# Modulated attention, gated recurrence, routed experts and a recurrent network over tokens

A Trainium2 kernel in raw Bass, and a series of changes to it. Each change is traced through the code, then its result is given.

The kernel runs four phases, `attention`, `recurrence`, `experts` and `shared_and_rnn`, each with one program per engine and its own SBUF and PSUM tensors. Attention works in rounds -3 to 16 that process several batches at different stages. Beside them the sync and gpsimd engines load 40 pieces of expert weights, split each into a high and a low part in `wparts`, and store both to the DRAM tensor `halves`. Later phases read `halves`, update `XT` in place, and finish with a recurrent network of 256 steps interleaved with the shared feed-forward network over 16-token chunks. Explicit semaphores with counted waits order all engines and DMAs.

## The inputs

The reference program's inputs, by name, type and shape:

~~~text
x: float32 [16, 256, 256]
cond_1024: float32 [16, 256]
L0_cond_position: float32 [256, 4, 2]
L0_cond_mod_w: float32 [256, 768]
L0_cond_mod_b: float32 [768]
L0_cond_w_qkv: float32 [256, 768]
L0_cond_w_out: float32 [256, 256]
L0_cond_q_norm_w: float32 [16]
L0_cond_k_norm_w: float32 [16]
L1_cond_W_f: float32 [256, 256]
L1_cond_b_f: float32 [256]
L1_cond_W_i: float32 [256, 256]
L1_cond_b_i: float32 [256]
L1_cond_W_h: float32 [256, 256]
L1_cond_b_h: float32 [256]
L2_cond_gate_w: float32 [768, 4]
L2_cond_gate_b: float32 [4]
L2_cond_time_w: float32 [256, 8]
L2_cond_time_b: float32 [8]
L2_cond_ew1: float32 [4, 256, 1024]
L2_cond_eb1: float32 [4, 1024]
L2_cond_ew2: float32 [4, 1024, 256]
L2_cond_eb2: float32 [4, 256]
L2_cond_sw1: float32 [256, 1024]
L2_cond_sb1: float32 [1024]
L2_cond_sw2: float32 [1024, 256]
L2_cond_sb2: float32 [256]
L3_cond_Wx: float32 [256, 256]
L3_cond_Wh: float32 [256, 256]
L3_cond_b: float32 [256]
~~~

## The kernel

This version passes the check below. Parts that the changes do not touch are left out, as marked.

~~~python
import concourse.bass as bass
from concourse import mybir
from contextlib import ExitStack
P = 128
B, T, D = 16, 256, 256
DC = D // P
TC = T // P
HEADS, HD = 16, 16
HP = HEADS // 2
SLOT = 64
NE, F = 4, 1024
FC = F // P
ROT = HD // 2
SEG = [(0, T // 3), (T // 3, 2 * (T // 3)), (2 * (T // 3), T)]
SMALL = [("mod_b", 6), ("b_f", 2), ("b_i", 2), ("b_h", 2), ("eb1", NE * FC), ("sb1", FC), ("eb2", NE * DC),
         ("sb2", DC), ("rnn_b", DC), ("cond", DC * B), ("qk_w", 2 * HD), ("gate_b", NE), ("time_b", 2 * NE),
         ("gate_w", 3 * DC * NE), ("time_w", DC * 2 * NE), ("pos", TC * ROT), ("rnn_b_row", D)]
SMALL_AT, SMALL_W = {}, 0
for _name, _width in SMALL:
    SMALL_AT[_name] = SMALL_W
    SMALL_W += _width
def later(b):
    return not isinstance(b, int) or b > 0
PRIMED = 1
class Steps:
    def __init__(self, eng, sem, base=0):
        self.eng, self.sem, self.base, self.n, self.last = eng, sem, base, 0, None
    def op(self, ins, sem=None, value=None):
        if sem is None:
            self.n += 1
# ... lines 31 to 33 left out
    def fence(self):
        self.eng.wait_ge(*self.last)
    def link(self, ins, sem=None, value=None):
        self.op(ins, sem, value)
        self.fence()
FILLS = [("scores", 0, 0), ("scores_max", 0, 1), ("scores", 1, 0), ("scores_max", 1, 1), ("scores", 2, 0), ("qk_rows", 2, 1),
# ... lines 40 to 43 left out
PLACE = {f[:2]: n for n, f in enumerate(FILLS)}
ROT_BANKS = 3
QUADS = HEADS // 4
def bank_of(kind, j=0):
    return PLACE[kind, j] % ROT_BANKS
def fills_in(r, k, end=None):
    return sum(1 for n, f in enumerate(FILLS[:end]) if n % ROT_BANKS == k and 0 <= r + f[2] < B)
def fills_before(r, kind, j=0):
    n = PLACE[kind, j]
    return sum(fills_in(q, n % ROT_BANKS) for q in range(-3, r)) + fills_in(r, n % ROT_BANKS, n)
def build(nc, x_tok, x_dm, small_in, mod_w, w_qkv, w_out, w_fih, ew1, ew2, sw1, sw2, wx, wh, out):
    fp32, fp32r = mybir.dt.float32, mybir.dt.float32r
    ALU, ACT, AX = mybir.AluOpType, mybir.ActivationFunctionType, mybir.AxisListType
    hold = ExitStack()
    def sb(stack, name, shape, dt=fp32):
        return stack.enter_context(nc.sbuf_tensor(name, shape, dt))
    def ps(stack, name, shape):
        return stack.enter_context(nc.psum_tensor(name, shape, fp32))
    def sem(stack, name):
        return stack.enter_context(nc.semaphore(name))
    with hold:
        XT = sb(hold, "XT", [P, DC, B, T])
# ... lines 66 to 71 left out
        halves = nc.dram_tensor("weight_halves", (NE + 1, 2, P, 2, DC * F), fp32).ap()
        def vec(name, a=None, z=None):
            at = SMALL_AT[name]
            width = dict(SMALL)[name]
            return small[:, at + (a or 0):at + (width if z is None else z)]
# ... lines 77 to 83 left out
def attention(nc, env):
# ... lines 85 to 89 left out
    with st:
# ... lines 91 to 116 left out
        QT = sb(st, "QT", [P, 2, HP, T], fp32r)
        KT = sb(st, "KT", [P, 2, HP, T], fp32r)
# ... lines 119 to 152 left out
        def piece(n):
            e, w, q = n // 8, n // 4 % 2, n % 4
            if w == 0:
                src = env["ew1"][e] if e < NE else env["sw1"]
                src = src[(q // 2) * P:(q // 2 + 1) * P, (q % 2) * PIECE:(q % 2 + 1) * PIECE]
            else:
                src = env["ew2"][e] if e < NE else env["sw2"]
                src = src[2 * q * P:2 * (q + 1) * P].rearrange("(c p) d -> p c d", p=P)
            return src, env["halves"][e, w, :, :, q * PIECE:(q + 1) * PIECE]
        def load_piece(sp, n):
            sp.wait_ge(pieces_split, n - 1) if n >= 2 else sp.wait_ge(mod_mm, 1)
            dst = raw_piece[n % 2]
            if n // 4 % 2:
                dst = dst.rearrange("p (c d) -> p c d", c=2)
            sp.dma_start(dst, piece(n)[0]).then_inc(pieces_in[n % 2], 16)
        def store_piece(sp, n):
            sp.wait_ge(pieces_split, n + 1)
            sp.dma_start(piece(n)[1], wparts[:, n % 2]).then_inc(env["pieces_out"][n % 2], 16)
        def split_piece(pool, n):
            pool.wait_ge(pieces_in[n % 2], 16 * (n // 2 + 1))
            if n >= 2:
                pool.wait_ge(env["pieces_out"][n % 2], 16 * (n // 2))
            nc.gpsimd.tensor_copy(wparts[:, n % 2, 0].bitcast(fp32r), raw_piece[n % 2]).then_inc(piece_hi, 1)
            pool.wait_ge(piece_hi, n + 1)
            nc.gpsimd.tensor_tensor(wparts[:, n % 2, 1].bitcast(fp32r), raw_piece[n % 2], wparts[:, n % 2, 0], ALU.subtract)\
                .then_inc(pieces_split, 1)
        def pieces_to(r):
            return max(0, 2 * (r + 1) + min(r + 1, 6))
        assert pieces_to(B) == PIECES
        qk_groups = qkraw[:].rearrange("p t (g e) -> p (t g) e", e=HD)
        ROUNDS = range(-3, B + 1)
        def has(r, ahead):
            return 0 <= r + ahead < B
        def await_full(eng, r, kind, j=0):
            eng.wait_ge(full[bank_of(kind, j)], fills_before(r, kind, j) + 1)
        def await_read(eng, r, kind, j=0):
            eng.wait_ge(free[bank_of(kind, j)], fills_before(r, kind, j) + 1)
        def evacuate_qk(eng, copy, r, par, i):
            dst = (QT, KT)[i % 2]
            await_full(eng, r, "qk_rows", i)
            k = bank_of("qk_rows", i)
            copy(dst[:, par, 4 * (i // 2):4 * (i // 2) + 4].rearrange("p h t -> p (h t)"),
                 pR[k][:].rearrange("p s n -> p (s n)")).then_inc(free[k], 1)
        block = st.enter_context(nc.Block())
        @block.sync
        def _(sp):
            x_view = env["x_tok"].rearrange("b (c p) d -> p b c d", p=P)
            sp.dma_start(small[:, :], env["small_in"]).then_inc(small_in_s, 16)
            sp.dma_start(xn[:, 0:4], x_view[:, 0:4]).then_inc(x_in[0], 16)
            sp.dma_start(modw[:], env["mod_w"].rearrange("(c p) n -> p c n", p=P)).then_inc(modw_in, 16)
            sp.dma_start(wqkv[:], env["w_qkv"].rearrange("(c p) n -> p c n", p=P)).then_inc(w_in, 16)
            for q in range(1, 4):
                sp.dma_start(xn[:, 4 * q:4 * q + 4], x_view[:, 4 * q:4 * q + 4]).then_inc(x_in[q], 16)
            sp.dma_start(wout[:], env["w_out"].rearrange("(c p) n -> p c n", p=P)).then_inc(xT_in, 16)
            for c in range(DC):
                sp.dma_start(XT[:, c], env["x_dm"][c * P:(c + 1) * P]).then_inc(xT_in, 16)
            later = env["later_loaded"]
            sp.dma_start(env["wfih_sb"][:], env["w_fih"].rearrange("(c p) n -> p c n", p=P)).then_inc(later, 16)
            def one(r, par):
                if has(r, 1):
                    sp.wait_ge(mrows_read, r + 2)
                    for s in range(2):
                        row = SLOT * s + 3 * HD
                        sp.dma_start(QT[row:row + 1, 1 - par].bitcast(fp32), mT[s * HP:(s + 1) * HP, :].bitcast(fp32))\
                            .then_inc(max_moved, 16)
                for n in range(pieces_to(r - 1), pieces_to(r)):
                    store_piece(sp, n)
                    if n + 2 < PIECES:
                        load_piece(sp, n + 2)
            for n in range(2):
                load_piece(sp, n)
            for r in ROUNDS:
                one(r, r % 2)
            sp.wait_ge(max_moved, 32 * B)
            for q in range(2):
                sp.wait_ge(env["pieces_out"][q], 16 * (PIECES // 2))
        @block.gpsimd
        def _(pool):
            s = Steps(pool, pool_step)
            s.link(nc.gpsimd.memset(ident[:], 0.0))
            s.op(nc.gpsimd.affine_select(out=ident[:], in_=ident[:], compare_op=ALU.not_equal, fill=1.0, base=0,
                                         pattern=[[-1, P]], channel_multiplier=1))
            s.op(nc.gpsimd.memset(vp[:], 1.0))
            s.op(nc.gpsimd.memset(eps8[:], 1e-8))
            s.op(nc.gpsimd.memset(eps6[:], 1e-6))
            s.link(nc.gpsimd.memset(slots32, 0.0))
            nc.gpsimd.memset(slots32[:, :, 1, :, 3 * HD:3 * HD + 1], 1.0).then_inc(pool_ready, 1)
            pool.wait_ge(pool_ready, 1)
            def one(r, par):
                if has(r, 2):
                    low_parts(r + 2)
                for n in range(pieces_to(r - 1), pieces_to(r)):
                    split_piece(pool, n)
                if has(r, 3):
                    rotate(r + 3)
            def rotate(b):
                s = Steps(pool, pool_step, 6 + 3 * b)
                pool.wait_ge(y_ready, b + 1)
                if b > 0:
                    pool.wait_ge(slots_act, 3 * b)
                    pool.wait_ge(slots_pool, b)
                for q in range(2):
                    s.op(nc.gpsimd.tensor_tensor(
                        yb[:, :, :, :, q::2].rearrange("p t q h j -> p (t q) h j"),
                        y[:, :, :, :, 1 - q:ROT:2].rearrange("p t q h j -> p (t q) h j"),
                        ropeB[:, :, :, :, q].rearrange("p t q j -> p (t q) j").unsqueeze(2)
                        .broadcast_to([P, 2 * TC, HEADS, ROT // 2]), ALU.mult))
                s.link(nc.gpsimd.tensor_tensor(
                    ya[:].rearrange("p t q h e -> p (t q) h e"), y[:].rearrange("p t q h e -> p (t q) h e"),
                    ropeA[:].rearrange("p t q e -> p (t q) e").unsqueeze(2).broadcast_to([P, 2 * TC, HEADS, HD]), ALU.mult))
                yav = ya[:, :, :, :, 0:ROT].rearrange("p t q h j -> p (t q) h j")
                nc.gpsimd.tensor_tensor(yav, yav, yb[:].rearrange("p t q h j -> p (t q) h j"), ALU.add).then_inc(ya_ready, 1)
                assert s.n == 3, s.n
            def low_parts(b):
                pool.wait_ge(hi_ready, b + 1)
                nc.gpsimd.tensor_tensor(slots[:, :, 0, :, HD:2 * HD], ya[:, :, 0], slots32[:, :, 0, :, 0:HD], ALU.subtract).then_inc(half_low, 1)
                nc.gpsimd.tensor_tensor(slots[:, :, 1, :, 2 * HD:3 * HD], ya[:, :, 1], slots32[:, :, 1, :, 0:HD], ALU.subtract)\
                    .then_inc(slots_pool, 1)
            for r in ROUNDS:
                one(r, r % 2)
        @block.scalar
        def _(act):
# ... lines 275 to 295 left out
            def save_raw(r):
# ... lines 297 to 299 left out
                k = bank_of("qk_raw")
                nc.scalar.copy(qkraw[:], pR[k][:]).then_inc(free[k], 1)
            def squares(r):
                await_read(act, r, "qk_raw")
# ... lines 304 to 322 left out
            def more_high_parts():
                nc.scalar.copy(slots[:, :, 0, :, 2 * HD:3 * HD], ya[:, :, 0]).then_inc(slots_act, 1)
                nc.scalar.copy(slots[:, :, 1, :, HD:2 * HD], ya[:, :, 1]).then_inc(slots_act, 2)
            def save(r, quad):
                act.wait_ge(pv_done, QUADS * r + quad + 1)
                nc.scalar.copy(oraw[:, quad], pO[:, 0:T]).then_inc(oraw_ready, 1)
            def max_row(r):
                act.wait_ge(mrows_done, r + 2)
                if r + 1 > 0:
                    act.wait_ge(max_moved, 32 * (r + 1))
                nc.scalar.copy(mT[:, :], pO[0:HEADS, T:2 * T]).then_inc(mrows_read, 1)
            def exponential(r, j):
                await_full(act, r, "scores", j)
# ... lines 336 to 340 left out
            def one(r, par):
                if has(r, 0):
                    exponential(r, 0)
                    exponential(r, 1)
                if has(r, -1):
                    save(r - 1, QUADS - 1)
                if has(r, 0):
                    exponential(r, 2)
                if has(r, 1):
                    copy_v(r + 1, 1 - par)
                if has(r, 0):
                    exponential(r, 3)
                if has(r, 3):
                    modulate(r + 3)
                if has(r, 1):
                    evacuate_qk(act, nc.scalar.copy, r, 1 - par, 3)
                if has(r, 0):
                    save(r, 0)
                    exponential(r, 4)
                if has(r, 2):
                    high_parts(r)
                if has(r, 0):
                    exponential(r, 5)
                if has(r, 2):
                    more_high_parts()
                if has(r, 0):
                    save(r, 1)
                if has(r, 3):
                    save_raw(r)
                if has(r, -1):
                    await_full(act, r, "out_rows")
                    k = bank_of("out_rows")
                    nc.scalar.copy(oT[:].rearrange("p c t -> p (c t)"), pR[k][:, 0]).then_inc(free[k], 1)
                if has(r, 0):
                    save(r, 2)
                if has(r, 3):
                    squares(r)
                if has(r, 0):
                    exponential(r, 6)
                if has(r, 1):
                    max_row(r)
                if has(r, 3):
                    root(r + 3)
                if has(r, 2):
                    evacuate_qk(act, nc.scalar.copy, r, par, 1)
                if has(r, 0):
                    exponential(r, 7)
# ... lines 388 to 390 left out
        def _(dve):
            s = Steps(dve, dve_step)
            def inverse_root(s, dst, v, tmp):
# ... lines 394 to 396 left out
                for _ in range(3):
# ... lines 398 to 400 left out
                    s.link(nc.vector.scalar_tensor_tensor(out=dst, in0=tmp, scalar=1.5, in1=dst, op0=ALU.add, op1=ALU.mult))
            def token_norms(a, z):
                n0, n1 = a * TC, z * TC
                for n in range(n0, n1):
                    s.op(nc.vector.bn_stats(stats[:, n], xn[:, n // TC, n % TC]))
                s.fence()
                for n in range(n0, n1):
                    s.op(nc.vector.bn_aggr(mv[:, n], stats[:, n]))
                s.fence()
                v = mv[:, n0:n1, 1]
                s.link(nc.vector.tensor_scalar(v, v, 1e-6, None, ALU.add))
                for _ in inverse_root(s, rstd[:, n0:n1], v, nmr[:, n0:n1]):
                    pass
                s.link(nc.vector.scalar_tensor_tensor(out=nmr[:, n0:n1], in0=mv[:, n0:n1, 0], scalar=-1.0, in1=rstd[:, n0:n1],
                                                      op0=ALU.mult, op1=ALU.mult))
            dve.wait_ge(small_in_s, 16)
            dve.wait_ge(sig_ready, 1)
            nc.vector.tensor_tensor(silu[:].rearrange("p c b -> p (c b)"), sig[:].rearrange("p c b -> p (c b)"),
                                    vec("cond"), ALU.mult).then_inc(silu_ready, 1)
            dve.wait_ge(x_in[0], 16)
            token_norms(0, 4)
            def normalise(b):
                if later(b):
                    dve.wait_ge(x_rows, b)
                for t in range(TC):
                    n = TC * b + t
                    nc.vector.tensor_scalar(xh[:, t], xn[:, bass.ds(b, 1), t].rearrange("p o d -> p (o d)"),
                                            rstd[:, bass.ds(n, 1)], nmr[:, bass.ds(n, 1)], ALU.mult, ALU.add).then_inc(xh_ready, 1)
# ... lines 429 to 449 left out
            ROOT = 4
            def maxima(r, j):
                await_full(dve, r, "scores_max", j)
                k = bank_of("scores_max", j)
                nc.vector.reduce_max(mx[:, :, 2 * j:2 * j + 2].rearrange("p t s -> p s t"),
                                     pR[k][:].rearrange("p s (t k) -> p s t k", t=TC), AX.X).then_inc(free[k], 1)
            def negated_maxima(r):
                for q in range(ROT_BANKS):
                    await_read(dve, r, "scores_max", max(i for i in range(HP) if bank_of("scores_max", i) == q))
                if r + 1 > 0:
                    dve.wait_ge(mrows_done, r + 1)
                nc.vector.tensor_scalar(nm[:].rearrange("p c (s g) -> p c g s", s=2),
                                        mx[:].rearrange("p c (g s) -> p c g s", s=2), -1.0, None, ALU.mult).then_inc(nm_ready, 1)
            def divide(r):
                await_full(dve, r, "norm_rows")
# ... lines 465 to 471 left out
            def add_projection(r):
                await_full(dve, r, "project")
                dve.wait_ge(xT_in, 48)
                k = bank_of("project")
                for c in range(DC):
                    xv = XT[:, c, r - 1]
                    i = nc.vector.scalar_tensor_tensor(out=xv, in0=pR[k][:, 0, c * T:(c + 1) * T],
                                                       scalar=modT[:, 2 * DC + c, r - 1:r], in1=xv, op0=ALU.mult, op1=ALU.add)
                    i.then_inc(half_projected if c == 0 else free[k], 1)
            normalise(0)
            def one(r, par):
                if r == -3:
                    normalise(1)
                    dve.wait_ge(x_in[1], 16)
                    dve.wait_ge(x_in[2], 16)
                    token_norms(4, 12)
                if r == -2:
                    dve.wait_ge(x_in[3], 16)
                    token_norms(12, 16)
                if has(r, 1):
                    maxima(r, 0)
                    maxima(r, 1)
                    evacuate_qk(dve, nc.vector.tensor_copy, r, 1 - par, 2)
                if has(r, -1):
                    divide(r)
                if has(r, 1):
                    maxima(r, 2)
                    maxima(r, 3)
                    maxima(r, 4)
                    maxima(r, 5)
                if r > -3 and has(r, 4):
                    normalise(r + 4)
                if has(r, 1):
                    maxima(r, 6)
                    maxima(r, 7)
                    negated_maxima(r)
                if has(r, 3):
                    sums_of_squares(r + 3)
                if has(r, -1):
                    add_projection(r)
                if has(r, 3):
                    root_step_of(r + 3)
                if has(r, 2):
                    evacuate_qk(dve, nc.vector.tensor_copy, r, par, 0)
                if has(r, 3):
                    scale_qk(r + 3)
            def sums_of_squares(b):
                s = Steps(dve, root_step, ROOT * b)
                dve.wait_ge(sq_ready, b + 1)
                s.link(nc.vector.reduce_sum(var[:], sq[:], AX.X), sq_used, b + 1)
                s.op(nc.vector.tensor_scalar(half[:], var[:], -0.5 / HD, -0.5e-6, ALU.mult, ALU.add))
            def root_step_of(b):
                s = Steps(dve, root_step, ROOT * b + 1)
                dve.wait_ge(rs_ready, b + 1)
                s.link(nc.vector.tensor_tensor(newton[:], rs[:], rs[:], ALU.mult))
                s.link(nc.vector.tensor_tensor(newton[:], newton[:], half[:], ALU.mult))
                s.link(nc.vector.scalar_tensor_tensor(out=rs[:], in0=newton[:], scalar=1.5, in1=rs[:], op0=ALU.add, op1=ALU.mult))
                assert s.n == ROOT - 1, s.n
            def scale_qk(b):
                if b > 0:
                    dve.wait_ge(ya_ready, b)
                nc.vector.tensor_tensor(y[:].rearrange("p t q h e -> p (t q h) e"), qk_groups,
                                        rs[:].unsqueeze(2).broadcast_to([P, TC * 2 * HEADS, HD]), ALU.mult).then_inc(y_ready, 1)
# ... lines 535 to 537 left out
        def _(pe):
# ... lines 539 to 562 left out
            def values_of(b):
                pe.wait_ge(hT_ready, min(b + 2, B))
                if b > 0:
                    pe.wait_ge(v_ready, b)
# ... lines 567 to 592 left out
            def one(r, par):
# ... lines 594 to 657 left out
                def maxima(j):
                    if has(r, 1):
                        if j % 4 == 0:
                            for i in range(j // 2, j // 2 + 2):
                                await_read(pe, r - 1 if i < 2 else r, "qk_rows", i)
                        scores_max(j)
                def weights(j):
# ... lines 665 to 721 left out
def recurrence(nc, env):
# ... lines 723 to 725 left out
    N = 2 * T
    UNITS = B
    st = ExitStack()
    with st:
# ... lines 730 to 749 left out
        def half(v, j):
            return v[:, j * T:(j + 1) * T]
        @block.sync
        def _(sp):
            sp.dma_start(env["raw1"][:], env["sw1"].rearrange("(c p) n -> p c n", p=P)).then_inc(env["shared_in"], 16)
            sp.dma_start(env["raw2"][:], env["sw2"].rearrange("(c p) n -> p c n", p=P)).then_inc(env["shared_in"], 16)
        @block.tensor
        def _(pe):
            pe.wait_ge(env["later_loaded"], 16)
            for n in range(UNITS):
                p, u = n // 2, n % 2
                for g, done in ((1, i_products), (0, f_products), (2, products)):
                    if n >= 2:
                        if g == 1:
                            pe.wait_ge(inverse, n - 1)
                        elif g == 2:
                            pe.wait_ge(new_ready, n - 1)
                    for c in range(DC):
                        i = nc.tensor.matmul(pg[n % 2][:, g], wfih[:, c, g * D + u * P:g * D + (u + 1) * P],
                                             XT[:, c, 2 * p:2 * p + 2], start=(c == 0), stop=(c == DC - 1))
                    i.then_inc(done, 1)
        @block.scalar
        def _(act):
            def open_gates(n):
                u, q = n % 2, n % 2
                act.wait_ge(i_products, n + 1)
                if n >= 2:
                    act.wait_ge(new_ready, n - 1)
                    act.wait_ge(kept, n - 1)
                nc.scalar.activation(ig[:, q], pg[q][:, 1], ACT.Sigmoid, bias=vec("b_i", u, u + 1)).then_inc(gates, 1)
                act.wait_ge(f_products, n + 1)
                nc.scalar.activation(fg[:, q], pg[q][:, 0], ACT.Sigmoid, bias=vec("b_f", u, u + 1)).then_inc(gates, 1)
                act.wait_ge(gates, 3 * n + 1)
                nc.scalar.activation(ie[:, q], ig[:, q], ACT.Identity, bias=eps8[:, 0:1]).then_inc(gates, 1)
            def seed(n):
                q = n % 2
                act.wait_ge(summed, n + 1)
                nc.scalar.activation(pg[q][:, 1], total[:, q], ACT.Ln).then_inc(log_ready, 1)
                act.wait_ge(log_ready, n + 1)
                nc.scalar.activation(pg[q][:, 1], pg[q][:, 1], ACT.Exp, scale=-1.0).then_inc(seed_ready, 1)
                nc.scalar.preload_act_table_set("sigmoid_and_others")
            def add_eps(n):
                q = n % 2
                act.wait_ge(normed, 2 * n + 2)
                if n >= 2:
                    act.wait_ge(hid_ready, n - 1)
                nc.scalar.activation(keep[:, q], fg[:, q], ACT.Identity, bias=eps8[:, 0:1]).then_inc(kept, 1)
            for n in range(-1, UNITS):
                if n + 1 < UNITS:
                    open_gates(n + 1)
                    nc.scalar.preload_act_table_set("natural_log_exp_and_others")
                    seed(n + 1)
                if n >= 0:
                    add_eps(n)
        @block.gpsimd
        def _(pool):
            def add_gates(n):
                pool.wait_ge(gates, 3 * (n + 1))
                nc.gpsimd.tensor_tensor(total[:, n % 2], fg[:, n % 2], ie[:, n % 2], ALU.add).then_inc(summed, 1)
            def normalise(n):
                q = n % 2
                pool.wait_ge(inverse, n + 1)
                nc.gpsimd.tensor_tensor(ig[:, q], ig[:, q], inv[:, q], ALU.mult).then_inc(normed, 1)
                nc.gpsimd.tensor_tensor(fg[:, q], fg[:, q], inv[:, q], ALU.mult).then_inc(normed, 1)
            def add_to_x(n):
                p, u, q = n // 2, n % 2, n % 2
                pool.wait_ge(hid_ready, n + 1)
                pool.wait_ge(products, 2 * (p + 1))
                xv = XT[:, u, 2 * p:2 * p + 2]
                nc.gpsimd.tensor_tensor(xv, xv, start[:, q].rearrange("p (j t) -> p j t", j=2), ALU.add).then_inc(added, 1)
                pool.wait_ge(added, 2 * n + 1)
                nc.gpsimd.tensor_tensor(xv, xv, hid[:, q].rearrange("p (j t) -> p j t", j=2), ALU.add).then_inc(added, 1)
            add_gates(0)
            for n in range(UNITS):
                if n + 1 < UNITS:
                    add_gates(n + 1)
                normalise(n)
                if n > 0:
                    add_to_x(n - 1)
            add_to_x(UNITS - 1)
# ... lines 830 to 873 left out
KEPT = [[0, 1, 3], [0, 2, 3], [0, 1, 2, 3]]
CH = 16
NCH = T // CH
PIECE = 512
PIECES = 8 * (NE + 1)
TOP = 2
def experts(nc, env):
# ... lines 881 to 884 left out
    JOBS = TOP * B
    EARLY = 6
    TICKS = JOBS * FC
    RING = 4
    st = ExitStack()
    with st:
# ... lines 891 to 912 left out
        with ExitStack() as routed:
# ... lines 914 to 938 left out
            ph = [ps(routed, f"ph{q}", [P, 512]) for q in range(RING)]
            py = [ps(routed, f"py{q}", [P, DC, 512]) for q in range(2)]
            pgate, ptime = py[1][:, 0, 0:B * NE], py[1][:, 1, 0:B * 2 * NE]
            up_done, gelu_done, hi_done, lo_done, down_done, y_added, y_part = (sem(routed, n) for n in (
                "up_done", "gelu_done", "hi_done", "lo_done", "down_done", "y_added", "y_part"))
            gate_in, gate_mm, exp_in, exp_done, tables, chosen_ready, b1_ready, x_hi, x_split, biased = (
                sem(routed, n) for n in ("gate_in", "gate_mm", "exp_in", "exp_done", "tables", "chosen_ready", "b1_ready", "x_hi",
                                         "x_split", "biased"))
            dve_step = sem(routed, "dve_step3")
            block = routed.enter_context(nc.Block())
            @block.sync
            def _(sp):
                sp.wait_ge(gate_mm, 1)
                for dst, src in ((wx_sb, "wx"), (wh_sb, "wh")):
                    sp.dma_start(dst[:], env[src].rearrange("(c p) n -> p c n", p=P)).then_inc(wxh_in, 16)
                for q in range(2):
                    sp.wait_ge(env["pieces_out"][q], 16 * (PIECES // 2))
                sp.wait_ge(chosen_ready, 1)
                for n in range(JOBS):
                    e = sp.value_load(which[0:1, n:n + 1], min_val=0, max_val=NE - 1)
                    load_weights(sp, n, halves[bass.ds(e, 1)], up_done, down_done)
                load_weights(sp, JOBS, halves[NE:NE + 1], up_done, down_done)
            @block.gpsimd
            def _(pool):
                nc.gpsimd.memset(ones[:], 1.0).then_inc(tables, 1)
                nc.gpsimd.memset(earlier[:], 0.0).then_inc(tables, 1)
                for e in range(NE):
                    nc.gpsimd.memset(number[:, e:e + 1], float(e)).then_inc(tables, 1)
                pool.wait_ge(tables, 2 + NE)
                for e in range(1, NE):
                    nc.gpsimd.memset(earlier[:, e, 0:e], 1.0).then_inc(tables, 1)
            @block.scalar
            def _(act):
                def first_gelu(f):
                    act.wait_ge(up_first, f + 1)
                    if f >= RING:
                        act.wait_ge(down_first, f - RING + 1)
                    nc.scalar.activation(g[:, f % RING], ph[f % RING][:, 0:T], ACT.Gelu_apprx_tanh,
                                         bias=vec("sb1", f, f + 1)).then_inc(gelu_first, 1)
                for f in range(EARLY):
                    first_gelu(f)
                nc.scalar.preload_act_table_set("natural_log_exp_and_others")
                act.wait_ge(exp_in, 1)
                nc.scalar.activation(lg[:], lg[:], ACT.Exp).then_inc(exp_done, 1)
                for f in range(EARLY, FC):
                    first_gelu(f)
                act.wait_ge(down_first, FC)
                nc.scalar.copy(y0, py[0][:, :, 0:T]).then_inc(y_kept, 1)
                act.wait_ge(b1_ready, 1)
                for t in range(TICKS):
                    n, f = t // FC, t % FC
                    act.wait_ge(up_done, t + 1)
                    if t >= RING:
                        act.wait_ge(lo_done, t - RING + 1)
                    nc.scalar.activation(g[:, t % RING], ph[t % RING][:, 0:T], ACT.Gelu_apprx_tanh, bias=b1[:, n, f:f + 1]).then_inc(gelu_done, 1)
            @block.vector
            def _(dve):
# ... lines 996 to 1004 left out
                for n, count in enumerate((T, sizes[0] + sizes[2], sizes[1] + sizes[2])):
                    s.op(nc.vector.tensor_scalar(agg[:, n], agg[:, n], 1.0 / count, None, ALU.mult))
                s.fence()
                s.op(nc.vector.tensor_tensor(prod, agg[:].rearrange("p n c b -> p (n c) b").unsqueeze(3).broadcast_to([P, 3 * DC, B, NE]),
                                             vec("gate_w").rearrange("p (k e) -> p k e", e=NE).unsqueeze(2).broadcast_to([P, 3 * DC, B, NE]),
                                             ALU.mult))
                nc.vector.tensor_tensor(prod2, silu[:].unsqueeze(3).broadcast_to([P, DC, B, 2 * NE]),
                                        vec("time_w").rearrange("p (k e) -> p k e", e=2 * NE).unsqueeze(2).broadcast_to([P, DC, B, 2 * NE]),
                                        ALU.mult).then_inc(gate_in, 1)
                dve.wait_ge(gate_mm, 1)
                s.op(nc.vector.tensor_tensor(lg[:], pgate.rearrange("p (b e) -> p b e", e=NE),
                                             vec("gate_b").unsqueeze(1).broadcast_to([P, B, NE]), ALU.add))
# ... lines 1017 to 1095 left out
                def add_y(n):
# ... lines 1097 to 1103 left out
                    for k, (a, z) in enumerate(SEG):
                        i = nc.vector.scalar_tensor_tensor(out=XT[:, :, b, a:z], in0=py[n % 2][:, :, a:z], scalar=cw[:, k, n:n + 1],
                                                           in1=XT[:, :, b, a:z], op0=ALU.mult, op1=ALU.add)
                        i.then_inc(y_part if k < 2 else y_added, 1)
                work = coefficients()
                for t in range(TICKS):
# ... lines 1110 to 1121 left out
            def _(pe):
# ... lines 1123 to 1144 left out
                for k in range(DC):
                    i = nc.tensor.matmul(ptime, ones[:], prod2[:, k].rearrange("p b e -> p (b e)"), start=(k == 0), stop=(k == DC - 1))
                i.then_inc(gate_mm, 1)
                for f in range(2, FC):
                    if EARLY + f - 2 < FC:
# ... lines 1150 to 1168 left out
                def down(t):
# ... lines 1170 to 1173 left out
                    if t == 0:
                        pe.wait_ge(y_kept, 1)
                    if f == 0 and n >= 2:
                        pe.wait_ge(y_added, n - 1)
# ... lines 1178 to 1191 left out
def shared_and_rnn(nc, env, ex):
# ... lines 1193 to 1196 left out
    N = B * CH
    BUF = TOP * B % 2
    QD = 4
    QW = P // QD
    RING = 3
    PAIRS = T // 2
    ITEMS = 6
    AHEAD, EXTRA, EXTRA_STEPS = 14, 3, 10
    st = ExitStack()
    with st:
# ... lines 1207 to 1225 left out
        def quad(w, j):
            return w.rearrange("p (k q) -> p k q", q=P)[:, :, QW * j:QW * (j + 1)]
        FFN = 2 * ITEMS * FC
# ... lines 1229 to 1249 left out
        def half(k):
            return slice(B * (k % 2), B * (k % 2) + B)
        @block.tensor
        def _(pe):
            def recur(k):
                pe.wait_ge(h_ready, k + 1)
                prev = hs[:, (k - 1) // CH % 2, (k - 1) % CH]
                dst = steps[k // 2 % 2].rearrange("p (k q) -> p k q", q=QW)
                for c in range(DC):
                    for j in range(QD):
                        i = nc.tensor.matmul(dst[QW * j:QW * (j + 1)], prev[:, c], quad(wh[:, c], j), start=False, stop=(c == DC - 1), skip_group_check=True)
                i.then_inc(step_done, 1)
# ... lines 1262 to 1270 left out
            def ffn(c, xs):
                for n in range(FC + 2):
                    if n < FC:
                        pe.wait_ge(gelu_ok, FC * (c - 1) + n + 1)
                        for k in range(DC):
                            whi, wlo = (w1[:, BUF, v, k, n * P:(n + 1) * P] for v in range(2))
# ... lines 1277 to 1282 left out
                            if k == DC - 1:
                                i.then_inc(up_ok, 1)
                            yield
                    if n >= 2:
                        f = n - 2
                        pe.wait_ge(lo_ok, FC * (c - 1) + f + RING + 1)
                        if f == 0:
                            pe.wait_ge(x_ready, c)
                        hi, lo = ghi[:, f % RING], glo[:, f % RING]
                        for m in range(DC):
# ... lines 1293 to 1299 left out
                            if m == DC - 1:
                                i.then_inc(down_ok, 1)
                            yield
            def all_ffn():
                for c in range(1, NCH):
                    yield from ffn(c, (slice(None), slice(0, B), slice(CH * c, CH * (c + 1))))
            pe.wait_ge(ex["wxh_in"], 32)
            for w in range(2):
                for h in range(2):
                    pe.wait_ge(ex["w_in"][w][h][BUF], 16 * (TOP * B // 2 + 1))
            work = all_ffn()
            for _ in range(AHEAD):
                next(work, None)
            pe.wait_ge(row1_set, 1)
            for half_pair in steps:
                dst = half_pair.rearrange("p (k q) -> p k q", q=QW)
                for j in range(QD):
                    i = nc.tensor.matmul(dst[QW * j:QW * (j + 1)], row1[:], quad(vec("rnn_b_row"), j), start=True, stop=True, skip_group_check=True)
                i.then_inc(bias_rows, 1)
            drive(0)
            for k in range(T):
                recur(k)
                if k % 2 == 0 and k // 2 + 1 < PAIRS:
                    drive(k // 2 + 1)
                for _ in range(quota(k)):
                    next(work, None)
        @block.scalar
        def _(act):
            def recur(k):
                q, s, at = k // CH // 2, k // CH % 2, k % CH
                act.wait_ge(pre_ready, k + 1)
                if at == 0:
                    act.wait_ge(staged_done[s], 2 * PRIMED + 2 * q)
                nc.scalar.activation(hs[:, s, at, :, half(at + 1)], preT[:, k % 2].rearrange("p (c b) -> p c b", c=DC)[:, :, half(k)],
                                     ACT.Tanh).then_inc(h_ready, 1)
            for k in range(-1, T):
                if k >= 0:
                    recur(k)
                for c, f in gelus_in[k]:
                    act.wait_ge(up_ok, FC * (c - 1) + f + 1)
                    act.wait_ge(lo_ok, FC * (c - 1) + f + 1)
                    nc.scalar.activation(g[:, f % RING], ph[f % RING][:, 0:N], ACT.Gelu_apprx_tanh,
                                         bias=vec("sb1", f, f + 1)).then_inc(gelu_ok, 1)
        @block.vector
        def _(dve):
            def bias_of_state():
                dve.wait_ge(zeroed, 2)
                nc.vector.tensor_copy(hs[:, 1, CH - 1, :, half(0)], vec("cond").rearrange("p (c b) -> p c b", c=DC)).then_inc(h_ready, 1)
                dve.wait_ge(bias_rows, 2)
                nc.vector.tensor_copy(bias_tile[:], steps[1]).then_inc(bias_kept, 1)
                dve.wait_ge(bias_kept, 1)
                for p in range(2):
                    nc.vector.tensor_copy(steps[p], bias_tile[:]).then_inc(bias_set, 1)
            def recur(k):
                dve.wait_ge(step_done, k + 1)
                nc.vector.transpose(preT[:, k % 2], steps[k // 2 % 2]).then_inc(pre_ready, 1)
                if k % 2 == 1 and k // 2 + 2 < PAIRS:
                    dve.wait_ge(pre_ready, k + 1)
                    nc.vector.tensor_copy(steps[k // 2 % 2], bias_tile[:]).then_inc(bias_set, 1)
            def split(c, f):
                dve.wait_ge(gelu_ok, FC * (c - 1) + f + RING + 1)
                dve.wait_ge(down_ok, FC * (c - 1) + f + 1)
                nc.vector.tensor_copy(ghi[:, f % RING], g[:, f % RING]).then_inc(hi_ok, 1)
                dve.wait_ge(hi_ok, FC * (c - 1) + f + 1)
                nc.vector.tensor_tensor(glo[:, f % RING], g[:, f % RING], ghi[:, f % RING].bitcast(fp32), ALU.subtract).then_inc(lo_ok, 1)
            def add_x(c):
                s = c % 2
                if c > 0:
                    dve.wait_ge(down_ok, FC * c + RING)
                dve.wait_ge(staged_done[s], 2 * PRIMED + 2 * (c // 2))
                for m in range(DC):
                    y = py[:, m, 0:N] if c > 0 else ex["y0"][:, m, :]
                    i = nc.vector.tensor_tensor(xc[:, s, m].rearrange("p t b -> p b t"), XT[:, m, :, CH * c:CH * (c + 1)],
                                                y.rearrange("p (b t) -> p b t", b=B), ALU.add)
                    i.then_inc(half_added if m == 0 else x_ready, 1)
            for k in range(-1, T):
                if k >= 0:
                    recur(k)
                for c in adds_in[k]:
                    add_x(c)
                if k < 0:
                    add_x(0)
                    bias_of_state()
                for c, f in splits_in[k]:
                    split(c, f)
        @block.gpsimd
        def _(pool):
            nc.gpsimd.memset(row1[:], 0.0).then_inc(zeroed, 1)
            pool.wait_ge(zeroed, 1)
            nc.gpsimd.memset(row1[0:1, :], 1.0).then_inc(row1_set, 1)
            nc.gpsimd.memset(hs[:], 0.0).then_inc(zeroed, 1)
            def stage(q, s):
                pool.wait_ge(h_ready, CH * (2 * q + s + 1) + 1)
                pool.wait_ge(out_done[s], 16 * PRIMED + 16 * q)
                for e in range(2):
                    nc.gpsimd.tensor_tensor(staged[:, s, e::2], xc[:, s, :, e::2].rearrange("p c t b -> p t c b"),
                                            hs[:, s, e::2, :, half(e + 1)], ALU.add).then_inc(staged_done[s], 1)
            with pool.Fori(0, NCH // 2) as i:
                stage(i, 0)
                stage(i, 1)
        @block.sync
        def _(sp):
            for s in range(2):
                sp.sem_inc(staged_done[s], 2 * PRIMED)
                sp.sem_inc(out_done[s], 16 * PRIMED)
            for signal in (gelu_ok, lo_ok, down_ok):
                sp.sem_inc(signal, RING)
            def send(q, s):
                sp.wait_ge(staged_done[s], 2 * PRIMED + 2 * q + 2)
                sp.dma_start(out[bass.ds(2 * q + s, 1)].rearrange("o p n -> p (o n)"), staged[:, s].rearrange("p t c b -> p (t c b)"))\
                    .then_inc(out_done[s], 16)
            with sp.Fori(0, NCH // 2) as i:
                send(i, 0)
                send(i, 1)
            for s in range(2):
                sp.wait_ge(out_done[s], 16 * PRIMED + 16 * (NCH // 2))
_INS = ["x_tok", "x_dm", "small", "mod_w", "w_qkv", "w_out", "w_fih", "ew1", "ew2", "sw1", "sw2", "wx", "wh"]
def kernel(x, cond_1024, L0_cond_position, L0_cond_mod_w, L0_cond_mod_b, L0_cond_w_qkv, L0_cond_w_out,
# ... lines 1418 to 1425 left out
    def columns(v):
        return np.reshape(np.asarray(v), (-1, P)).T
# ... lines 1428 to 1450 left out
    args = [nc.dram_tensor("in_" + n, arrays[n].shape, mb.dt.from_np(arrays[n].dtype), kind="ExternalInput").ap() for n in _INS]
    out = nc.dram_tensor("out_dm", (NCH, P, DC * B * CH), mb.dt.float32, kind="ExternalOutput").ap()
# ... lines 1453 to 1457 left out
~~~

## The check

Each version is built for the chip and then run in the instruction-level simulator with its race detector on. The run must end, and the outputs must be finite and agree with the reference within bounds. A version can fail by a data race (a PSUM bank conflict among them), a semaphore race, a deadlock, NaN or inf, wrong values, a read of memory that it has not written, or a refusal by the build. The simulator fills memory that was never written with NaN and refuses most reads of bytes that still belong to an earlier tile.

## Change 1, to the kernel above

~~~diff
--- before.py
+++ after.py
@@ -1336,14 +1336,14 @@
                 if k >= 0:
                     recur(k)
                 for c, f in gelus_in[k]:
-                    act.wait_ge(up_ok, FC * (c - 1) + f + 1)
-                    act.wait_ge(lo_ok, FC * (c - 1) + f + 1)
+                    act.wait_ge(up_ok, FC * c + f + 1)
+                    act.wait_ge(lo_ok, FC * c + f + 1)
                     nc.scalar.activation(g[:, f % RING], ph[f % RING][:, 0:N], ACT.Gelu_apprx_tanh,
                                          bias=vec("sb1", f, f + 1)).then_inc(gelu_ok, 1)
         @block.vector
         def _(dve):
             def bias_of_state():
-                dve.wait_ge(zeroed, 2)
+                dve.wait_ge(zeroed, 1)
                 nc.vector.tensor_copy(hs[:, 1, CH - 1, :, half(0)], vec("cond").rearrange("p (c b) -> p c b", c=DC)).then_inc(h_ready, 1)
                 dve.wait_ge(bias_rows, 2)
                 nc.vector.tensor_copy(bias_tile[:], steps[1]).then_inc(bias_kept, 1)
@@ -1357,37 +1357,36 @@
                     dve.wait_ge(pre_ready, k + 1)
                     nc.vector.tensor_copy(steps[k // 2 % 2], bias_tile[:]).then_inc(bias_set, 1)
             def split(c, f):
-                dve.wait_ge(gelu_ok, FC * (c - 1) + f + RING + 1)
-                dve.wait_ge(down_ok, FC * (c - 1) + f + 1)
+                dve.wait_ge(gelu_ok, FC * c + f + RING + 1)
+                dve.wait_ge(down_ok, FC * c + f + 1)
                 nc.vector.tensor_copy(ghi[:, f % RING], g[:, f % RING]).then_inc(hi_ok, 1)
-                dve.wait_ge(hi_ok, FC * (c - 1) + f + 1)
+                dve.wait_ge(hi_ok, FC * c + f + 1)
                 nc.vector.tensor_tensor(glo[:, f % RING], g[:, f % RING], ghi[:, f % RING].bitcast(fp32), ALU.subtract).then_inc(lo_ok, 1)
             def add_x(c):
                 s = c % 2
-                if c > 0:
-                    dve.wait_ge(down_ok, FC * c + RING)
+                dve.wait_ge(down_ok, FC * (c + 1) + RING)
                 dve.wait_ge(staged_done[s], 2 * PRIMED + 2 * (c // 2))
                 for m in range(DC):
-                    y = py[:, m, 0:N] if c > 0 else ex["y0"][:, m, :]
                     i = nc.vector.tensor_tensor(xc[:, s, m].rearrange("p t b -> p b t"), XT[:, m, :, CH * c:CH * (c + 1)],
-                                                y.rearrange("p (b t) -> p b t", b=B), ALU.add)
+                                                py[:, m, 0:N].rearrange("p (b t) -> p b t", b=B), ALU.add)
                     i.then_inc(half_added if m == 0 else x_ready, 1)
             for k in range(-1, T):
                 if k >= 0:
                     recur(k)
                 for c in adds_in[k]:
-                    add_x(c)
-                if k < 0:
-                    add_x(0)
-                    bias_of_state()
+                    if k >= 0:
+                        add_x(c)
                 for c, f in splits_in[k]:
                     split(c, f)
+                    if (c, f) == (0, FC - 1):
+                        add_x(0)
+                        bias_of_state()
         @block.gpsimd
         def _(pool):
+            nc.gpsimd.memset(hs[:], 0.0).then_inc(zeroed, 1)
             nc.gpsimd.memset(row1[:], 0.0).then_inc(zeroed, 1)
-            pool.wait_ge(zeroed, 1)
+            pool.wait_ge(zeroed, 2)
             nc.gpsimd.memset(row1[0:1, :], 1.0).then_inc(row1_set, 1)
-            nc.gpsimd.memset(hs[:], 0.0).then_inc(zeroed, 1)
             def stage(q, s):
                 pool.wait_ge(h_ready, CH * (2 * q + s + 1) + 1)
                 pool.wait_ge(out_done[s], 16 * PRIMED + 16 * q)
~~~

In shared_and_rnn, the scalar and vector engines count feed-forward semaphores from chunk 0, add_x always reads py, add_x(0) and bias_of_state move behind split (0, FC - 1), and gpsimd clears hs first. Two things are to be checked: whether the up_ok, lo_ok and down_ok counts awaited are ones that ffn and split produce, and whether bias_of_state is reached so that h_ready can start.

`ffn` raises `up_ok` once per `f`, and `all_ffn` runs `for c in range(1, NCH)`, so production starts at chunk 1. The sync engine adds RING = 3 to `gelu_ok`, `lo_ok` and `down_ok`, and nothing to `up_ok`. For item (1, 0) the scalar engine now waits for `up_ok` at 8 + 0 + 1 = 9, and `split(1, 0)` waits for `gelu_ok` at 8 + 0 + 3 + 1 = 12. `ffn` asks for `gelu_ok` at n + 1, so with 3 only n = 0, 1 and 2 pass, and `up_ok` cannot exceed 3.

`add_x(0)` and `bias_of_state` now run only after split (0, FC - 1), an item of a chunk that `all_ffn` never produces. `x_ready` and `h_ready` therefore stay at 0. `add_x(0)` would also read `py` for a chunk not computed there, but it is never reached.

The circle closes. The tensor engine needs `x_ready` at 1, and `h_ready` at 1 in `recur(0)`, from the vector engine. That engine needs `gelu_ok` at 12 from the scalar engine, which needs nine `up_ok` from the tensor engine.

Verdict: it deadlocks.

Result: the version deadlocked.

~~~text
DeadlockException: Deadlock detected!
simulate(): machine quiescent with 5 timeline(s) still parked — deadlock:
  Core 0: DVE waits for ACT, ACT waits for PE, PE waits for DVE.
  The program has branches, so an instruction said to be still to come may never run.
  Core 0: DVE is stuck at I-20625 (EventSemaphore, just before kernel.py:1362): gelu_ok (Sem213) is 3 and must be >= 12. ACT I-19736 (Activation, kernel.py:1341) would add 1, but comes 1 instruction after I-19735, where ACT is stuck; 119 more instructions would add to it.
  Core 0: ACT is stuck at I-19735 (EventSemaphore, just before kernel.py:1341): up_ok (Sem212) is 2 and must be >= 9. PE I-14502 (Matmult, kernel.py:1282) would add 1, but comes 29 instructions after I-14471, where PE is stuck; 117 more instructions would add to it.
[cut]
~~~

## Change 2, to the kernel above

~~~diff
--- before.py
+++ after.py
@@ -176,9 +176,6 @@
             pool.wait_ge(piece_hi, n + 1)
             nc.gpsimd.tensor_tensor(wparts[:, n % 2, 1].bitcast(fp32r), raw_piece[n % 2], wparts[:, n % 2, 0], ALU.subtract)\
                 .then_inc(pieces_split, 1)
-        def pieces_to(r):
-            return max(0, 2 * (r + 1) + min(r + 1, 6))
-        assert pieces_to(B) == PIECES
         qk_groups = qkraw[:].rearrange("p t (g e) -> p (t g) e", e=HD)
         ROUNDS = range(-3, B + 1)
         def has(r, ahead):
@@ -215,7 +212,7 @@
                         row = SLOT * s + 3 * HD
                         sp.dma_start(QT[row:row + 1, 1 - par].bitcast(fp32), mT[s * HP:(s + 1) * HP, :].bitcast(fp32))\
                             .then_inc(max_moved, 16)
-                for n in range(pieces_to(r - 1), pieces_to(r)):
+                for n in range(2 * (r + 3), 2 * (r + 4)):
                     store_piece(sp, n)
                     if n + 2 < PIECES:
                         load_piece(sp, n + 2)
@@ -241,7 +238,7 @@
             def one(r, par):
                 if has(r, 2):
                     low_parts(r + 2)
-                for n in range(pieces_to(r - 1), pieces_to(r)):
+                for n in range(2 * (r + 3), 2 * (r + 4)):
                     split_piece(pool, n)
                 if has(r, 3):
                     rotate(r + 3)
@@ -480,14 +477,6 @@
                     i.then_inc(half_projected if c == 0 else free[k], 1)
             normalise(0)
             def one(r, par):
-                if r == -3:
-                    normalise(1)
-                    dve.wait_ge(x_in[1], 16)
-                    dve.wait_ge(x_in[2], 16)
-                    token_norms(4, 12)
-                if r == -2:
-                    dve.wait_ge(x_in[3], 16)
-                    token_norms(12, 16)
                 if has(r, 1):
                     maxima(r, 0)
                     maxima(r, 1)
@@ -499,7 +488,7 @@
                     maxima(r, 3)
                     maxima(r, 4)
                     maxima(r, 5)
-                if r > -3 and has(r, 4):
+                if has(r, 4):
                     normalise(r + 4)
                 if has(r, 1):
                     maxima(r, 6)
@@ -515,6 +504,10 @@
                     evacuate_qk(dve, nc.vector.tensor_copy, r, par, 0)
                 if has(r, 3):
                     scale_qk(r + 3)
+                if r == -3:
+                    for q in range(1, 4):
+                        dve.wait_ge(x_in[q], 16)
+                        token_norms(4 * q, 4 * q + 4)
             def sums_of_squares(b):
                 s = Steps(dve, root_step, ROOT * b)
                 dve.wait_ge(sq_ready, b + 1)
~~~

The change spreads the weight pieces evenly, two per round from round -3, and moves normalise(1) later in that round and the remaining token_norms calls to its end. Two things are to be checked: whether the bytes of wparts are free for split_piece to write from round -3 on, and whether token_norms has filled rstd and nmr for each batch before normalise reads them.

`split_piece` writes `wparts[:, n % 2]` and `store_piece` reads it; no other printed line touches it. Piece n waits for `pieces_in[n % 2]` and, from n = 2, for `pieces_out[n % 2]` at 16 * (n // 2), so the store of piece n - 2 has finished reading. These counts follow n, not the round. Twenty rounds of two give 40 = PIECES on both engines.

From round -2 on, the pieces split in round r are loaded by sync in its round r - 1, for r from 0 to 15 behind `mrows_read` at r + 1. `max_row(r - 1)` raises that count, for r up to 14 after the scalar engine has copied `ya` of batch r + 1, which `rotate(r + 1)` made in gpsimd's round r - 2. No circle forms.

`token_norms(0, 4)` fills batches 0 to 3 before the rounds. Rounds -3, -2 and -1 normalise batches 1, 2 and 3. Batches 4 to 15 are filled at the end of round -3, each group behind an `x_in[q]` load that sync issues before its first wait, and each ending in a fenced `link`. `normalise(4)` comes in round 0 on the same in-order queue.

Verdict: it passes the check.

Result: the version passed the check.

## Change 3, on top of change 2

~~~diff
--- before.py
+++ after.py
@@ -1309,6 +1309,8 @@
                 for j in range(QD):
                     i = nc.tensor.matmul(dst[QW * j:QW * (j + 1)], row1[:], quad(vec("rnn_b_row"), j), start=True, stop=True, skip_group_check=True)
                 i.then_inc(bias_rows, 1)
+            for _ in range(AHEAD):
+                next(work, None)
             drive(0)
             for k in range(T):
                 recur(k)
@@ -1329,14 +1331,14 @@
                 if k >= 0:
                     recur(k)
                 for c, f in gelus_in[k]:
-                    act.wait_ge(up_ok, FC * (c - 1) + f + 1)
-                    act.wait_ge(lo_ok, FC * (c - 1) + f + 1)
+                    act.wait_ge(up_ok, FC * c + f + 1)
+                    act.wait_ge(lo_ok, FC * c + f + 1)
                     nc.scalar.activation(g[:, f % RING], ph[f % RING][:, 0:N], ACT.Gelu_apprx_tanh,
                                          bias=vec("sb1", f, f + 1)).then_inc(gelu_ok, 1)
         @block.vector
         def _(dve):
             def bias_of_state():
-                dve.wait_ge(zeroed, 2)
+                dve.wait_ge(zeroed, 1)
                 nc.vector.tensor_copy(hs[:, 1, CH - 1, :, half(0)], vec("cond").rearrange("p (c b) -> p c b", c=DC)).then_inc(h_ready, 1)
                 dve.wait_ge(bias_rows, 2)
                 nc.vector.tensor_copy(bias_tile[:], steps[1]).then_inc(bias_kept, 1)
@@ -1350,37 +1352,36 @@
                     dve.wait_ge(pre_ready, k + 1)
                     nc.vector.tensor_copy(steps[k // 2 % 2], bias_tile[:]).then_inc(bias_set, 1)
             def split(c, f):
-                dve.wait_ge(gelu_ok, FC * (c - 1) + f + RING + 1)
-                dve.wait_ge(down_ok, FC * (c - 1) + f + 1)
+                dve.wait_ge(gelu_ok, FC * c + f + RING + 1)
+                dve.wait_ge(down_ok, FC * c + f + 1)
                 nc.vector.tensor_copy(ghi[:, f % RING], g[:, f % RING]).then_inc(hi_ok, 1)
-                dve.wait_ge(hi_ok, FC * (c - 1) + f + 1)
+                dve.wait_ge(hi_ok, FC * c + f + 1)
                 nc.vector.tensor_tensor(glo[:, f % RING], g[:, f % RING], ghi[:, f % RING].bitcast(fp32), ALU.subtract).then_inc(lo_ok, 1)
             def add_x(c):
                 s = c % 2
-                if c > 0:
-                    dve.wait_ge(down_ok, FC * c + RING)
+                dve.wait_ge(down_ok, FC * (c + 1) + RING)
                 dve.wait_ge(staged_done[s], 2 * PRIMED + 2 * (c // 2))
                 for m in range(DC):
-                    y = py[:, m, 0:N] if c > 0 else ex["y0"][:, m, :]
                     i = nc.vector.tensor_tensor(xc[:, s, m].rearrange("p t b -> p b t"), XT[:, m, :, CH * c:CH * (c + 1)],
-                                                y.rearrange("p (b t) -> p b t", b=B), ALU.add)
+                                                py[:, m, 0:N].rearrange("p (b t) -> p b t", b=B), ALU.add)
                     i.then_inc(half_added if m == 0 else x_ready, 1)
             for k in range(-1, T):
                 if k >= 0:
                     recur(k)
                 for c in adds_in[k]:
-                    add_x(c)
-                if k < 0:
-                    add_x(0)
-                    bias_of_state()
+                    if k >= 0:
+                        add_x(c)
                 for c, f in splits_in[k]:
                     split(c, f)
+                    if (c, f) == (0, FC - 1):
+                        add_x(0)
+                        bias_of_state()
         @block.gpsimd
         def _(pool):
+            nc.gpsimd.memset(hs[:], 0.0).then_inc(zeroed, 1)
             nc.gpsimd.memset(row1[:], 0.0).then_inc(zeroed, 1)
-            pool.wait_ge(zeroed, 1)
+            pool.wait_ge(zeroed, 2)
             nc.gpsimd.memset(row1[0:1, :], 1.0).then_inc(row1_set, 1)
-            nc.gpsimd.memset(hs[:], 0.0).then_inc(zeroed, 1)
             def stage(q, s):
                 pool.wait_ge(h_ready, CH * (2 * q + s + 1) + 1)
                 pool.wait_ge(out_done[s], 16 * PRIMED + 16 * q)
~~~

The change adds a second AHEAD pull before drive(0), counts scalar and vector feed-forward waits from chunk 0, makes add_x always read py, and puts add_x(0) and bias_of_state behind split (0, FC - 1). Two things are to be checked: whether the awaited up_ok, lo_ok and down_ok counts match what ffn and split produce, and whether bias_of_state is reached so that h_ready can start.

`all_ffn` starts at chunk 1, and sync primes `gelu_ok`, `lo_ok` and `down_ok` with RING = 3. In `ffn(1)`, n = 0, 1 and 2 ask for `gelu_ok` at 1, 2 and 3, which the primed value meets. After the third up product comes the down product of f = 0, which waits for `lo_ok` at 0 + 0 + 3 + 1 = 4, with 3 there. The pulls, now twice AHEAD = 14, can carry the tensor engine no further than this wait, with `up_ok` at 3.

For (1, 0) the scalar engine waits for `up_ok` at 8 + 0 + 1 = 9. `split(1, 0)`, which would raise `lo_ok`, waits for `gelu_ok` at 8 + 0 + 3 + 1 = 12 against 3. So the tensor engine waits for the vector engine, that for the scalar engine, and that for six more up products of the tensor engine.

`bias_of_state` and `add_x(0)` are called only after split (0, FC - 1). Chunk 0 is never produced by `all_ffn`, so `h_ready` could not start even without that circle. The circle is met first, because the added pulls precede `drive(0)` and `recur(0)`.

Verdict: it deadlocks.

Result: the version deadlocked.

~~~text
DeadlockException: Deadlock detected!
simulate(): machine quiescent with 5 timeline(s) still parked — deadlock:
  Core 0: PE waits for DVE, DVE waits for ACT, ACT waits for PE.
  The program has branches, so an instruction said to be still to come may never run.
  Core 0: PE is stuck at I-14503 (EventSemaphore, just before kernel.py:1288): lo_ok (Sem215) is 3 and must be >= 4. DVE I-20656 (TensorTensor, kernel.py:1359) would add 1, but comes 2 instructions after I-20653, where DVE is stuck; 119 more instructions would add to it.
  Core 0: DVE is stuck at I-20653 (EventSemaphore, just before kernel.py:1357): gelu_ok (Sem213) is 3 and must be >= 12. ACT I-19764 (Activation, kernel.py:1336) would add 1, but comes 1 instruction after I-19763, where ACT is stuck; 119 more instructions would add to it.
[cut]
~~~

## Change 4, to the kernel above

~~~diff
--- before.py
+++ after.py
@@ -224,8 +224,6 @@
             for r in ROUNDS:
                 one(r, r % 2)
             sp.wait_ge(max_moved, 32 * B)
-            for q in range(2):
-                sp.wait_ge(env["pieces_out"][q], 16 * (PIECES // 2))
         @block.gpsimd
         def _(pool):
             s = Steps(pool, pool_step)
~~~

The change deletes the wait on both pieces_out semaphores with which the sync engine ended its program in attention. Two things are to be checked: whether the wait on pieces_out that sync makes in experts covers every read of halves by load_weights, and whether the last store_piece transfers have read wparts before any later phase writes the bytes it held.

`load_weights` is the reader of `halves` in experts. Before the first call sync runs `sp.wait_ge(env["pieces_out"][q], 16 * (PIECES // 2))` for both q, which is 320 each. Forty stores, twenty per semaphore, give exactly 320, so every piece has landed in DRAM before it is read.

The stores of pieces 38 and 39 are issued in round 16, behind `pieces_split` at 39 and 40. Sync then waits only for `max_moved`, which counts the row moves. The highest `pieces_out` wait in attention is that of `split_piece` for pieces 38 and 39, 16 * 19 = 304. By the Trainium skill's page "DMA: Bandwidth & Descriptors", only the full completion count shows that a transfer is done; having issued it shows nothing.

`wparts` belongs to attention, and its bytes are free for the phases that follow. In experts the first gpsimd instruction is `nc.gpsimd.memset(ones[:], 1.0)`, with no wait in front of it; sync's wait at 320 holds only sync's own queue. The memset writes bytes of `wparts` with `pieces_out[0]` known at 304, unordered against the store of piece 38, which is a data race.

Verdict: it fails with a data race.

Result: the version failed with a data race.

~~~text
RaceCondition: Single-core race (core 0)
WRITE(ones) without proper synchronization with prior op READ(wparts) that updates pieces_out0 to 320, but this WRITE only waited on pieces_out0 >= 304. The prior op is SDMA packets on HWDGE queue of SP (qSPDynamicHW) engines 0,1,2,3,4,5,6,7,8,9,10,11,12,13,14,15 (#121 on engine 0).
Prior Instruction I-268 :  SP DMACopy wait:S[pieces_split]>=39 out=[dt.float32@weight_halves_set+4719616:[[2048, 256], [1, 1], [1, 512]]] in=[dt.float32@wparts_set:[[2048, 128], [512, 2], [1, 512]]] queue=qSPDynamicHW mode=Copy oob_is_err=True cce_op=AluOpType.bypass single_packet=False ant_dge_precooked=False  update:S[pieces_out0]+=16
Current Instruction I-8100 :  PL Memset out=[dt.float32@ones_set:[[128, 128], [1, 128]]] mode=Const constant=1065353216  update:S[tables]++1
~~~
